# A change to a kernel

A Trainium2 kernel in raw Bass. Each change is traced through the code before it is run; then its result is given, and at the end why.

## The inputs

From the reference program:

~~~python
kernel_name = 'mk_adaln_d4_jaxref_r8_15a42c'
~~~

The reference program's inputs, by name, type and shape:

~~~text
L0_attn_x: float32 [16, 256, 256]
L0_attn_log_decay: float32 [16]
L0_attn_Wq: float32 [256, 256]
L0_attn_Wk: float32 [256, 256]
L0_attn_Wv: float32 [256, 256]
L0_attn_Wo: float32 [256, 256]
L0_attn_Wg1: float32 [256, 16]
L0_attn_Wg2: float32 [16, 256]
L0_attn_norm_w: float32 [256]
L0_ffn_lut: float32 [16]
L0_ffn_gate_idx: int32 [688, 256]
L0_ffn_up_idx: int32 [688, 256]
L0_ffn_down_idx: int32 [256, 688]
L0_c: float32 [16, 256]
L0_wmod: float32 [256, 1536]
L1_attn_Wq: float32 [256, 256]
L1_attn_Wk: float32 [256, 256]
L1_attn_Wv: float32 [256, 256]
L1_attn_Wo: float32 [256, 256]
L1_attn_lq1: float32 [8]
L1_attn_lk1: float32 [8]
L1_attn_lq2: float32 [8]
L1_attn_lk2: float32 [8]
L1_ffn_gate_w: float32 [8, 256]
L1_ffn_expert_w: float32 [8, 256, 256]
L1_ffn_expert_b: float32 [8, 256]
L1_c: float32 [16, 256]
L1_wmod: float32 [256, 1536]
L2_attn_B: float32 [128, 256]
L2_attn_C: float32 [256, 128]
L2_attn_D: float32 [256]
L2_ffn_weight: float32 [256, 256]
L2_ffn_lora_A: float32 [8, 16, 256]
L2_ffn_lora_B: float32 [8, 256, 16]
L2_ffn_router_w: float32 [8, 256]
L2_c: float32 [16, 256]
L2_wmod: float32 [256, 1536]
L3_attn_w_qkv: float32 [256, 768]
L3_attn_w_out: float32 [256, 256]
L3_attn_decay_param: float32 [16]
L3_ffn_select_weight: float32 [8, 256, 8]
L3_ffn_select_mean_diff: float32 [8, 256]
L3_ffn_imp_center: float32 [8]
L3_ffn_imp_slope: float32 [8]
L3_ffn_lora_update: float32 [8, 256, 8]
L3_ffn_lora_degen: float32 [8, 256, 8]
L3_ffn_bias_w: float32 [8, 256]
L3_ffn_debias_w: float32 [8, 256]
L3_c: float32 [16, 256]
L3_wmod: float32 [256, 1536]
~~~

## The kernel

This version passes the check below. Parts that the changes do not touch are left out, as marked.

~~~python
import math
from contextlib import ExitStack
import numpy as np
import concourse.bass as bass
from concourse import mybir
F32 = mybir.dt.float32
F32R = mybir.dt.float32r
BF16 = mybir.dt.bfloat16
I32 = mybir.dt.int32
ALU = mybir.AluOpType
ACT = mybir.ActivationFunctionType
AX = mybir.AxisListType
P = 128
B = 16
T = 256
TT = T // P
D = 256
KH = D // P
# ... lines 19 to 21 left out
HEADS = 16
HD = D // HEADS
# ... lines 24 to 30 left out
E = 8
NS = 64
# ... lines 33 to 52 left out
        self.sem, self.base, self.per = sem, base, per
# ... lines 54 to 60 left out
class Signals:
    def __init__(self, sig):
        self.stat_raw, self.stat, self.rstd_raw, self.rstd, self.xn = \
            sig("stat_raw"), sig("stat"), sig("rstd_raw"), sig("rstd"), sig("xn")
        self.xT, self.h, self.hfree, self.y, self.x = \
            sig("xT"), sig("h"), sig("hfree"), sig("y"), sig("x")
        self.acc, self.acc0, self.att, self.ax = \
            sig("acc"), sig("acc0"), sig("att"), sig("ax")
        self.bias_ps, self.clip, self.den_ps, self.e, self.ed = \
# ... lines 70 to 77 stand in the diff
        self.max_ps, self.mparts, self.ms, self.msplit, self.mx = \
            sig("max_ps"), sig("mparts"), sig("ms"), sig("msplit"), sig("mx")
        self.n_ps, self.num, self.o, self.oT, self.og = \
            sig("n_ps"), sig("num"), sig("o"), sig("oT"), sig("og")
        self.ogT, self.ogT_ps, self.oms, self.otok_ps, self.p_ps = \
            sig("ogT"), sig("ogT_ps"), sig("oms"), sig("otok_ps"), sig("p_ps")
        self.bits, self.leaf, self.tree = sig("bits"), sig("leaf"), sig("tree")
        self.parts, self.pick, self.picked, self.prob, self.pv = \
            sig("parts"), sig("pick"), sig("picked"), sig("prob"), sig("pv")
        self.q, self.q_ps, self.qs, self.rden = sig("q"), sig("q_ps"), sig("qs"), sig("rden")
        self.rl, self.rn, self.rn_raw, self.rt, self.scan = \
            sig("rl"), sig("rn"), sig("rn_raw"), sig("rt"), sig("scan")
        self.score, self.se_ps, self.split, self.sq, self.state = \
            sig("score"), sig("se_ps"), sig("split"), sig("sq"), sig("state")
        self.state_ps, self.sumk, self.tk, self.u, self.unit_ps = \
            sig("state_ps"), sig("sumk"), sig("tk"), sig("u"), sig("unit_ps")
        self.v, self.v_ps, self.wx, self.wx_ps, self.y1 = \
            sig("v"), sig("v_ps"), sig("wx"), sig("wx_ps"), sig("y1")
# ... lines 96 to 103 stand in the diff
    for i in range(first, lo):
        slot(Idx(None, i))
    with eng.Fori(lo // 2, hi // 2) as r:
        slot(Idx(r * 2, 0))
        slot(Idx(r * 2, 1))
    for i in range(hi, last + 1):
        slot(Idx(None, i))
def layout(**inputs):
# ... lines 112 to 114 left out
    two = lambda w: np.ascontiguousarray(w.reshape(KH, P, -1).transpose(1, 0, 2))
# ... lines 116 to 118 left out
    ident = np.eye(P, dtype=f)
# ... lines 120 to 147 left out
    out["ident_b"] = ident.astype(bf)
    out["later4"] = np.ascontiguousarray(np.broadcast_to(low.T[:, None], (P, 4, P))).astype(bf)
    out["earlier4"] = np.ascontiguousarray(np.broadcast_to(low[:, None], (P, 4, P))).astype(bf)
    out["no_max"] = np.zeros((3, 16, T), bf)
    out["l1_we"] = np.ascontiguousarray(a["L1_ffn_expert_w"].reshape(E, KH, P, D).transpose(2, 1, 0, 3))
    out["l1_gw"], out["l1_eb"] = two(a["L1_ffn_gate_w"].T), a["L1_ffn_expert_b"]
    out["l2_la"], out["l2_w"] = two(a["L2_ffn_lora_A"].reshape(P, D).T), two(a["L2_ffn_weight"].T)
    out["l2_rw"] = two(a["L2_ffn_router_w"].T)
# ... lines 156 to 172 stand in the diff
    ctx = ExitStack()
    with ctx:
        def sem(name):
            return ctx.enter_context(nc.semaphore(name))
        taken = {}
        def sb(name, shape, dt=F32, stack=ctx):
            taken[stack] = taken.get(stack, 0) + math.prod(shape[1:]) * (2 if dt == BF16 else 4)
            return stack.enter_context(nc.sbuf_tensor(name, shape, dt))
        common = ["stat_raw", "stat", "rstd_raw", "rstd", "xn", "xT", "h", "hfree", "y", "x"]
        per_phase = {
# ... lines 183 to 187 left out
            "L1_ffn": {"logit_ps": 1, "lcopy": 1, "rt": 16, "ed": 1, "e": 1, "g": 1, "gT_ps": 1, "gT": 1,
                       "bias_ps": 1, "acc0": 1, "unit_ps": 7, "acc": 16, "h_hi": 1, "h_lo": 1},
            "L2_ffn": {"logit_ps": 1, "lcopy": 1, "rt": 16, "ed": 1, "e": 1, "g": 1, "gT_ps": 1, "gT": 1,
                       "wx_ps": 1, "wx": 1, "ax": 1, "y_ps": 1},
            "L1_attn": {"q_ps": 1, "k_ps": 1, "q": 1, "k": 1, "v": 1, "split": 2, "parts": 1, "max_ps": 24, "max": 24,
                        "msplit": 6, "mparts": 2, "mT_ps": 2, "mT": 2, "score": 24, "prob": 24, "pv": 8, "oT": 8,
                        "otok_ps": 4, "rl": 4, "u": 4, "att": 1, "sq": 1, "ms": 1, "rn_raw": 1, "rn": 1, "og": 1,
                        "ogT_ps": 1, "ogT": 1, "y_ps": 1},
# ... lines 196 to 202 stand in the diff
        names = common + sorted({n for d in per_phase.values() for n in d})
        sems = {n: sem(n) for n in names}
        ga_in = [sem("ga_in0"), sem("ga_in1")]
        base = {n: 0 for n in names}
        sigs = []
        for p in range(first, last):
            per = {n: 1 for n in common} | per_phase.get(PHASES[p], {})
            sigs.append(Signals(lambda n: Sig(sems[n], base[n], per.get(n, 0))))
# ... lines 211 to 224 left out
        X = sb("X", [P, B, TT, D])
        ident = sb("ident", [P, P])
# ... lines 227 to 229 left out
        hT = [sb(f"hT{i}", [P, KH, T]) for i in range(2)]
# ... lines 231 to 250 left out
        PS = ctx.enter_context(nc.psum_tensor("PS", [P, 8, 512], F32))
        half_set = sem("half_set")
        setup = {n: sem("set_" + n) for n in ("exp", "wo", "decay", "pads", "dexp", "dsum", "ddec",
                                                    "we_hi", "we_lo", "lut_step", "f_ps", "f_step", "f_set", "a_zero", "a_wo", "a_dot", "a_exp", "a_lam",
                                                    "a_pad", "a_one")}
        wbuf = lambda n, shape, k=2, dt=F32: [sb(f"{n}{i}", shape, dt, work) for i in range(k)]
        work = ExitStack()
        we_lo = sb("we_lo", [P, KH, E, D], F32, work)
        work.close()
        work = ExitStack()
        l1_we = sb("l1_we", [P, KH, E, D], F32, work)
        l1_gw = sb("l1_gw", [P, KH, E], F32, work)
        l1_eb = sb("l1_eb", [E, D], F32, work)
        l1_acc = wbuf("l1_acc", [P, TT, D])
        work.close()
        work = ExitStack()
        l2_la, l2_w = sb("l2_la", [P, KH, P], F32, work), sb("l2_w", [P, KH, D], F32, work)
        l2_rw, l2_lb = sb("l2_rw", [P, KH, E], F32, work), sb("l2_lb", [P, D], F32, work)
        l2_sel = sb("l2_sel", [E, P], F32, work)
        l2_ax = wbuf("l2_ax", [P, T])
# ... lines 271 to 289 stand in the diff
        l2_dd_set = sem("l2_dd_set")
        ffn_size = max(taken[w] for w in taken if w is not ctx)
        beyond = ffn_size - 4 * (2 * KH * INTER + FT * D)
        work = ExitStack()
        wmod = [sb(f"wmod{i}", [P, KH, SECTIONS * D], F32, work) for i in range(LAYERS)]
        g_out = [sb(f"g_out{i}", [B, 2, D], F32, work) for i in range(LAYERS)]
        work.close()
        work = ExitStack()
# ... lines 298 to 304 left out
        work = ExitStack()
# ... lines 306 to 328 left out
        gate = wbuf("l0_gate", [P, TT, D])
        work.close()
        work = ExitStack()
# ... lines 332 to 354 left out
        before = taken[work] + 9 * 1024 - here
        work = ExitStack()
        sb("before", [P, before // 4], F32, work)
        act_sb, hid = wbuf("l0f_act", [P, T], 3), wbuf("l0f_hid", [P, T], 3)
# ... lines 359 to 362 left out
        work = ExitStack()
# ... lines 364 to 367 left out
        work = ExitStack()
# ... lines 369 to 375 left out
        l3_sk, l3_kv, l3_skv, l3_qs = (sb("l3_" + n, [P, KH, T], F32, work) for n in ("sk", "kv", "skv", "qs"))
# ... lines 377 to 405 left out
        def ln_rstd(pool, pl, s, b):
# ... lines 407 to 409 left out
            pool.tensor_tensor(rs[b.par][:, :], mv[b.par][:, :, 1], eps[:, 0:TT], ALU.add).then_inc(s.rstd_raw.sem, 1)
# ... lines 411 to 429 left out
        def modulate(act, pl, s, b):
            sub = first + pl
            act.wait_ge(*s.xT(b))
            if has(pl, b - 2):
                act.wait_ge(*s.hfree(b - 2))
            for kh in range(KH):
                last_ = act.activation(hT[b.par][:, kh, :], PS[:, 0, kh * T:(kh + 1) * T], ACT.Identity,
                                       bias=modT[:, sub, 0, kh, bass.ds(b.n, 1)],
# ... lines 438 to 450 left out
        def add_to_x(pool, pl, s, b):
            pool.wait_ge(*s.y(b))
            pool.tensor_tensor(xb(b), xb(b), y_sb[b.par][:, :, :], ALU.add).then_inc(s.x.sem, 1)
# ... lines 454 to 469 left out
        def ahead(step, eng, pl, i, k):
            b = i + k
            if b.reg is not None or b.off < B:
                if b.ok and (b.reg is not None or b.off >= begun.get((step, pl), 0)):
                    step(eng, pl, sigs[pl], b)
            elif i.off < B and pl + 1 < len(sigs) and b.off - B < depth(step, pl + 1):
                step(eng, pl + 1, sigs[pl + 1], Idx(None, b.off - B))
                begun[step, pl + 1] = b.off - B + 1
# ... lines 478 to 482 left out
        def mod_tensor(pe):
            pe.wait_ge(const_in, 16 * n_const)
            pe.wait_ge(M["silu"], 1)
            for i in range(LAYERS):
# ... lines 487 to 494 left out
                for sub in range(2):
                    for c in range(2):
                        for m in range(KH):
                            at = ((sub * 2 + c) * KH + m) * B
# ... lines 499 to 511 left out
        def mod_vector(dve):
            for i in range(LAYERS):
# ... lines 514 to 526 left out
                dve.scalar_tensor_tensor(g_out[i][:, :, :], twice, -1.0, size, ALU.add, ALU.mult).then_inc(M["ga"], 1)
# ... lines 528 to 531 left out
                dve.tensor_scalar(to[:, :, 1, :], cols[:, :, 1, :], 1.0, None, ALU.add).then_inc(M["col"], 1)
                if i == 0:
                    early(ln_stats, dve)
                    early(ln_apply, dve)
                    if first == 0:
                        dve.wait_ge(setup["exp"], 1)
                        dve.tensor_tensor(l0_decay[:, :, :], l0_decay[:, :, :],
                                          causal[:, :].unsqueeze(1).broadcast_to([P, HEADS, T]), ALU.mult).then_inc(setup["decay"], 1)
# ... lines 540 to 545 left out
        def bank(i, rows=P):
            return PS[0:rows, i, :]
        JOBS = [(m, r, first_) for m in range(KH) for first_ in (True, False) for r in range(4)]
        N_JOBS = len(JOBS)
        def l0a_tensor(pe, pl, s):
# ... lines 551 to 559 left out
            def project_q(b):
                pe.wait_ge(*s.h(b))
                if (b - 1).ok:
                    pe.wait_ge(*s.gate(b - 1))
# ... lines 564 to 580 left out
            def project_g1(b):
# ... lines 582 to 584 left out
                last_.then_inc(s.hfree.sem, 1)
            def project_gate(b):
# ... lines 587 to 591 left out
                last_.then_inc(s.gate_ps.sem, 1)
# ... lines 593 to 643 left out
            def out(b):
# ... lines 645 to 649 left out
                last_.then_inc(s.y_ps.sem, 1)
# ... lines 651 to 686 left out
        def l0a_scalar(act, pl, s):
# ... lines 688 to 698 left out
            def slot(i):
# ... lines 700 to 710 left out
                if i.ok:
# ... lines 712 to 718 left out
                    act.wait_ge(*s.hfree(i))
                    if d.ok:
                        act.wait_ge(*s.gate_ps(d))
                    act.activation(g1T[i.par][:, :], PS[0:HD, 2, 0:T], ACT.Copy).then_inc(s.kg.sem, 1)
# ... lines 723 to 930 left out
        def l0f_vector(dve, pl, s):
# ... lines 932 to 938 left out
            def slot(i):
# ... lines 940 to 942 left out
                if i.ok:
                    for m in range(FT):
# ... lines 945 to 950 left out
                        dve.tensor_tensor(hid[m % 3][0:r, :], act_sb[m % 3][0:r, :], PS[0:r, 1 + m % 3, T:2 * T],
                                          ALU.mult).then_inc(s.hid.sem, 1)
                        if m == 0 and (i - 2).ok:
                            dve.wait_ge(*s.y_ps(i - 2))
                        if m == 0:
                            ahead(ln_apply, dve, pl, i, 1)
                        dve.wait_ge(*s.hid(i, m + 1))
                        split_hi(dve, hid_parts[i.par][0:r, 0, m, :], hid[m % 3][0:r, :]).then_inc(s.hid_hi.sem, 1)
                        if m == 4 and (i + 1).ok:
                            high_bits(i + 1)
                if (i - 1).ok:
                    dve.wait_ge(*s.y_ps(i - 1))
                    gated(dve, pl, s, i - 1, bank(4).rearrange("p (t d) -> p t d", t=TT))
            slots(dve, slot, -2, (4, 14), B)
        def l0f_pool(pool, pl, s):
# ... lines 966 to 970 left out
            def slot(i):
                ahead(ln_rstd, pool, pl, i, 2)
                if i.ok:
                    for m in range(FT):
                        r = rows_of(m)
                        pool.wait_ge(*s.hid_hi(i, m + 1))
                        pool.tensor_tensor(hid_parts[i.par][0:r, 1, m, :].bitcast(F32R), hid[m % 3][0:r, :], hid_parts[i.par][0:r, 0, m, :],
                                           ALU.subtract).then_inc(s.hid_lo.sem, 1)
# ... lines 979 to 987 left out
        def l3a_tensor(pe, pl, s):
# ... lines 989 to 999 left out
            def denominators(b):
# ... lines 1001 to 1003 left out
                for t in range(TT):
                    for m in range(KH):
                        at = t * HEADS + m * (P // HD)
# ... lines 1007 to 1018 left out
            def out(b):
# ... lines 1020 to 1026 left out
                last_.then_inc(s.y_ps.sem, 1)
# ... lines 1028 to 1042 left out
        def l3a_scalar(act, pl, s):
# ... lines 1044 to 1046 left out
            def elu_parts(i, n, ps, done):
                act.wait_ge(*ps(i))
# ... lines 1049 to 1059 left out
            def slot(i):
                if i.ok:
                    elu_parts(i, 0, s.q_ps, s.eq)
                    elu_parts(i, 1, s.k_ps, s.ek)
                    act.wait_ge(*s.hfree(i))
# ... lines 1065 to 1071 left out
        def l3a_vector(dve, pl, s):
            memory_free(dve, pl)
            def features(i, n, done, ready):
# ... lines 1075 to 1078 left out
                dve.scalar_tensor_tensor(l3_qk[n][:, :, :].rearrange("p k t -> p (k t)"), l3_e[n][:, :], 1.0, l3_r[n][:, :],
                                         ALU.min, ALU.add).then_inc(done.sem, 1)
            def over_den(b):
# ... lines 1082 to 1087 left out
                dve.reciprocal(den, den).then_inc(s.rden.sem, 1)
            def slot(i):
# ... lines 1090 to 1101 left out
                if (i - 2).ok:
                    dve.wait_ge(*s.y_ps(i - 2))
# ... lines 1104 to 1118 left out
            dve.tensor_scalar(l3_dec[:, :], l3_dec[:, :], 1.0, None, ALU.add).then_inc(setup["dsum"], 1)
            dve.wait_ge(setup["dsum"], 1)
            dve.reciprocal(l3_dec[:, :], l3_dec[:, :]).then_inc(setup["ddec"], 1)
            dve.wait_ge(setup["ddec"], 1)
            slots(dve, slot, -2, (6, 14), B + 1)
        def l3a_pool(pool, pl, s):
            memory_free(pool, pl)
            def slot(i):
                ahead(ln_rstd, pool, pl, i, 2)
                if i.ok:
# ... lines 1129 to 1140 left out
                    if (b - 2).ok:
                        pool.wait_ge(*s.y_ps(b - 2))
# ... lines 1143 to 1164 left out
        def route(dve, pl, s, b):
            n = [0]
            def link(ins):
                n[0] += 1
                ins.then_inc(s.rt.sem, 1)
# ... lines 1170 to 1178 left out
            dve.tensor_tensor(rt_d[:, :], rt_m[:, 1, :], rt_m[:, 0, :], ALU.subtract).then_inc(s.ed.sem, 1)
# ... lines 1180 to 1185 left out
            dve.tensor_tensor(rt_g[b.par][:, :, :], rt_o[:, 0], rt_o[:, 1], ALU.add).then_inc(s.g.sem, 1)
        def route_exp(act, pl, s, b):
            act.wait_ge(*s.ed(b))
            if PHASES[first + pl] == "L3_ffn":
                act.activation(l3_ee[:, :, :], l3_ez[:, :, :], ACT.Exp).then_inc(s.e.sem, 1)
            else:
                act.activation(rt_e[:, :], rt_d[:, :], ACT.Exp).then_inc(s.e.sem, 1)
        def gates_T(pe, pl, s, b, bk):
            pe.wait_ge(*s.g(b))
            if (b - 1).ok:
                pe.wait_ge(*s.gT(b - 1))
            for t in range(TT):
                last_ = pe.transpose(PS[0:E, bk, t * P:(t + 1) * P], rt_g[b.par][:, t, :], ident[:, :])
            last_.then_inc(s.gT_ps.sem, 1)
        def gates_T_copy(act, pl, s, b, bk):
            act.wait_ge(*s.gT_ps(b))
            act.activation(rt_gT[:, :], PS[0:E, bk, 0:T], ACT.Copy).then_inc(s.gT.sem, 1)
        def l1f_tensor(pe, pl, s):
# ... lines 1204 to 1206 left out
            def slot(i):
                b = i
                if b.ok:
                    for u in range(8):
# ... lines 1211 to 1220 left out
                        last_.then_inc((s.hfree if u == 7 else s.unit_ps).sem, 1)
# ... lines 1222 to 1254 left out
        def l1f_vector(dve, pl, s):
# ... lines 1256 to 1261 left out
            dve.tensor_tensor(we_lo[:, :, :, :].bitcast(F32R), l1_we[:, :, :, :], we_hi[:, :, :, :], ALU.subtract).then_inc(setup["we_lo"], 1)
            def high_bits(b):
                dve.wait_ge(*s.h(b))
                if (b - 2).ok:
                    dve.wait_ge(*s.hfree(b - 2))
                split_hi(dve, h_parts[b.par][:, 0], hT[b.par][:, :, :]).then_inc(s.h_hi.sem, 1)
            def slot(i):
# ... lines 1269 to 1271 left out
                if b.ok:
                    n = 0
                    for q in range(4):
                        for e in range(2):
                            for t in range(TT):
                                if n == 0:
                                    dve.wait_ge(*s.acc0(b))
                                if e == 0:
                                    u = 2 * q + t
                                    if u == 7:
                                        dve.wait_ge(*s.hfree(b))
# ... lines 1283 to 1287 left out
                                dve.scalar_tensor_tensor(l1_acc[b.par][:, t, :], bank(1 + (2 * q + t) % 4)[:, e * D:(e + 1) * D],
                                                         rt_g[b.par][:, t, x_:x_ + 1], l1_acc[b.par][:, t, :],
                                                         ALU.mult, ALU.add).then_inc(s.acc.sem, 1)
# ... lines 1291 to 1318 left out
        def l2f_tensor(pe, pl, s):
            psum_free(pe, pl)
            pe.wait_ge(w_in[5], 16 * len(weights[5]))
            def slot(i):
# ... lines 1323 to 1341 left out
                if b.ok:
# ... lines 1343 to 1346 left out
                    last_.then_inc(s.y_ps.sem, 1)
                if i.ok:
                    for kh in range(KH):
                        last_ = pe.matmul(bank(1)[:, 0:T], l2_la[:, kh, :], h[:, kh, :], start=kh == 0, stop=kh == 1)
                    last_.then_inc(s.hfree.sem, 1)
# ... lines 1352 to 1367 left out
        def l2f_vector(dve, pl, s):
            memory_free(dve, pl)
            def slot(i):
# ... lines 1371 to 1374 left out
                if b.ok:
                    dve.wait_ge(*s.wx(b))
                    dve.wait_ge(*s.hfree(b))
                    if (b - 2).ok:
                        dve.wait_ge(*s.y_ps(b - 2))
                    dve.tensor_tensor(l2_ax[b.par][:, :], bank(1)[:, 0:T], l2_wx[:, :], ALU.mult).then_inc(s.ax.sem, 1)
                ahead(ln_stats, dve, pl, i, 2)
                if b.ok:
                    dve.wait_ge(*s.y_ps(b))
                    gated(dve, pl, s, b, PS[:, 3 + 2 * b.par:5 + 2 * b.par, 0:D])
            slots(dve, slot, -2, (4, 14), B)
# ... lines 1386 to 1397 stand in the diff
                    pe.wait_ge(*s.h(i))
# ... lines 1399 to 1435 stand in the diff
                    for t in range(TT):
# ... lines 1437 to 1464 stand in the diff
                    route_exp(act, pl, s, i - 1)
# ... lines 1466 to 1476 stand in the diff
            slots(act, slot, -1, (4, 14), B + 1)
# ... lines 1478 to 1518 stand in the diff
                    if (b - 1).ok:
                        dve.wait_ge(*s.y_ps(b - 1))
                    dve.tensor_tensor(l3_zz[:, :], PS[0:NS + E, 7, 0:T], l3_mx[b.par][:, :], ALU.mult).then_inc(s.zz.sem, 1)
                if (i - 1).ok:
                    b = i - 1
                    n = [0]
                    def link(ins):
                        n[0] += 1
                        ins.then_inc(s.tk.sem, 1)
# ... lines 1528 to 1532 left out
                    dve.tensor_scalar(l3_oms[b.par][:, :], rt_m[:, 0, :], -1.0, 1.0, ALU.mult, ALU.add).then_inc(s.oms.sem, 1)
                    dve.tensor_tensor(rt_g[b.par][:, :, :], rt_o[:, 0], rt_m[:, 0, :].unsqueeze(2).broadcast_to([P, TT, E]),
                                      ALU.mult).then_inc(s.g.sem, 1)
                if (i - 2).ok:
                    b = i - 2
                    dve.wait_ge(*s.y_ps(b))
                    if (b - 1).ok:
                        dve.wait_ge(*s.y(b - 1))
                    for t in range(TT):
                        dve.scalar_tensor_tensor(l3_y1[:, t, :], l3_ht[b.par][:, t, :], l3_oms[b.par][:, t:t + 1],
                                                 bank(4)[:, t * D:(t + 1) * D], ALU.mult, ALU.add).then_inc(s.y1.sem, 1)
# ... lines 1544 to 1562 left out
        def l1a_tensor(pe, pl, s):
# ... lines 1564 to 1579 left out
            def project_v(b, t):
# ... lines 1581 to 1585 left out
                if t == TT - 1:
                    last_.then_inc(s.hfree.sem, 1)
# ... lines 1588 to 1653 left out
            def values(b, gg):
# ... lines 1655 to 1659 left out
                at = gg % 2 * T
# ... lines 1661 to 1687 left out
            def out(b):
# ... lines 1689 to 1693 left out
                last_.then_inc(s.y_ps.sem, 1)
# ... lines 1695 to 1733 left out
        def l1a_scalar(act, pl, s):
# ... lines 1735 to 1737 left out
            def copy_maxT(b, half_):
# ... lines 1739 to 1741 left out
                act.activation(maxT[half_][:, :], PS[0:48, 1, :].bitcast(BF16)[:, 0:T], ACT.Copy).then_inc(s.mT.sem, 1)
# ... lines 1743 to 1757 left out
            def slot(i):
                if (i + 1).ok:
                    for n, ps, done, scale in ((1, s.k_ps, s.k, 1.0), (0, s.q_ps, s.q, QK_SCALE)):
                        act.wait_ge(*ps(i + 1))
# ... lines 1762 to 1776 left out
                if (i + 1).ok:
                    act.wait_ge(*s.hfree(i + 1))
# ... lines 1779 to 1793 left out
        def l1a_vector(dve, pl, s):
# ... lines 1795 to 1800 left out
            dve.tensor_reduce(lam[:, 0:2], lam_p[:, :, :], AX.X, ALU.add).then_inc(setup["a_dot"], 1)
# ... lines 1802 to 1805 left out
            def maxima(b, gg):
                for n in range(3):
# ... lines 1808 to 1813 left out
                    dve.tensor_reduce(to, src, AX.X, ALU.max, negate=True).then_inc(s.max.sem, 1)
            def by_token(b):
                for n in range(4):
# ... lines 1817 to 1820 left out
                    dve.reciprocal(rl_, o[:, :, HD]).then_inc(s.rl.sem, 1)
                    dve.wait_ge(*s.rl(b, n + 1))
                    dve.tensor_tensor(l1_t[:, qt, 16 * gh:16 * gh + 16, :], o[:, :, 0:HD],
                                      rl_.unsqueeze(2).broadcast_to([P, 16, HD]), ALU.mult).then_inc(s.u.sem, 1)
            def subtract(b):
# ... lines 1826 to 1829 left out
            def slot(i):
                ahead(ln_stats, dve, pl, i, 3)
                for k in range(8):
# ... lines 1833 to 1838 left out
                    if (i - 1).ok:
# ... lines 1840 to 1842 left out
                        if k == 5:
                            dve.wait_ge(*s.sq(b))
                            dve.tensor_reduce(l1_ms[:, :], l1_sq[:, :, :], AX.X, ALU.add).then_inc(s.ms.sem, 1)
# ... lines 1846 to 1850 left out
                if (i - 1).ok:
                    dve.wait_ge(*s.y_ps(i - 1))
# ... lines 1853 to 1870 left out
        def l1a_pool(pool, pl, s):
# ... lines 1872 to 1875 left out
            def split_qk(b):
                pool.wait_ge(*s.q(b))
                pool.wait_ge(*s.k(b))
                pool.tensor_tensor(qk_rest[:, :, :], qk32[:, :, :], qk_parts[b.par][:, 0, :, :], ALU.subtract).then_inc(s.split.sem, 1)
                pool.wait_ge(*s.split(b, 1))
                pool.tensor_tensor(qk_parts[b.par][:, 1, :, :], qk_rest[:, :, :], zero[:, :].unsqueeze(1).broadcast_to([P, 2, KH * T]), ALU.add).then_inc(s.split.sem, 1)
# ... lines 1882 to 1884 left out
            def split_max(b, half_):
# ... lines 1886 to 1894 left out
                pool.tensor_tensor(part(0), m, nil, ALU.add).then_inc(s.msplit.sem, 1)
                pool.wait_ge(*s.msplit(b, 3 * half_ + 1))
                pool.tensor_tensor(rest, m, part(0), ALU.subtract).then_inc(s.msplit.sem, 1)
                pool.wait_ge(*s.msplit(b, 3 * half_ + 2))
                pool.tensor_tensor(part(1), rest, nil, ALU.add).then_inc(s.msplit.sem, 1)
                pool.wait_ge(*s.msplit(b, 3 * half_ + 3))
                pool.tensor_tensor(part(2), rest, part(1), ALU.subtract).then_inc(s.mparts.sem, 1)
            def slot(i):
# ... lines 1903 to 1907 left out
                if (i - 1).ok:
                    b = i - 1
                    pool.wait_ge(*s.att(b))
                    pool.tensor_tensor(l1_sq[:, :, :], l1_att[:, :, :], l1_att[:, :, :], ALU.mult).then_inc(s.sq.sem, 1)
                    pool.wait_ge(*s.ms(b))
                    pool.tensor_tensor(l1_ms[:, :], l1_ms[:, :], eps_sum1[:, 0:TT * HEADS], ALU.add).then_inc(s.rn_raw.sem, 1)
# ... lines 1914 to 1927 left out
        def l1a_stack_sync(sp, pl, s, i):
# ... lines 1929 to 1934 left out
            for pr in range(2):
# ... lines 1936 to 1942 left out
                sp.dma_start(QS[i.par][r0:r0 + 3, :, pr, :], ins["no_max"]).then_inc(stack_in[i.par], 16)
# ... lines 1944 to 1954 left out
        def l2a_tensor(pe, pl, s):
# ... lines 1956 to 1958 left out
            def slot(i):
# ... lines 1960 to 1968 left out
                if b.ok:
# ... lines 1970 to 1978 left out
                    last_.then_inc(s.hfree.sem, 1)
            slots(pe, slot, -1, (2, 14), B - 1)
        def l2a_scalar(act, pl, s):
            memory_free(act, pl)
            def slot(i):
                if i.ok:
                    act.wait_ge(*s.state_ps(i))
                    if has(0, i - 2):
                        act.wait_ge(*s.hfree(i - 2))
                    act.activation(l2_st[i.par][:, :], PS[:, 1, 0:T], ACT.Tanh).then_inc(s.state.sem, 1)
                ahead(modulate, act, pl, i, 1)
            slots(act, slot, -1, (2, 14), B - 1)
        def l2a_vector(dve, pl, s):
# ... lines 1992 to 1996 left out
            def slot(i):
                ahead(ln_stats, dve, pl, i, 2)
                ahead(ln_apply, dve, pl, i, 1)
                if i.ok:
                    dve.wait_ge(*s.hfree(i))
# ... lines 2002 to 2016 left out
        rows = lambda x: x.partition_broadcast(P)
        tables = [(l0_ld[:, :], rows(ins["l0_ld"])), (l0_age[:, :], ins["l0_age"]), (causal[:, :], ins["causal"])]
        weights = {0: [(l0_w[n][:, :, :], ins["l0_w" + n]) for n in "qkvo"] + [
            (l0_wg1[:, :, :], ins["l0_wg1"]), (l0_wg2[:, :], ins["l0_wg2"]), (rank[:, :, :], ins["rank"]),
            (l0_nw[:, :], ins["l0_nw"]), (l0_side[:, :], ins["l0_side"]), (l0_lut[:, :], rows(ins["l0_lut"]))],
            1: [],
            2: [(l1_w[n][:, :, :], ins["l1_w" + n]) for n in "qkvo"] + [
                (lam_v[:, :, :, :], rows(ins["lam_v"])), (ident_b[:, :], ins["ident_b"]), (later4[:, :, :], ins["later4"]),
                (earlier4[:, :, :], ins["earlier4"])],
# ... lines 2026 to 2035 stand in the diff
        @block.sync
        def _(sp):
            for to, src in consts:
                sp.dma_start(to, src).then_inc(const_in, 16)
            for i in range(LAYERS):
                sp.dma_start(wmod[i][:, :, :], ins["wmod"][i].rearrange("(k p) n -> p k n", p=P)).then_inc(wmod_in[i], 16)
                if i == 0 and first == 0:
                    for to, src in tables:
                        sp.dma_start(to, src).then_inc(table_in, 16)
                if i == 1:
                    sp.dma_start(X[:, 0:4], ins["x"][0:4].rearrange("b t p d -> p b t d")).then_inc(x_in[0], 16)
# ... lines 2047 to 2053 left out
            if first == 0:
                sp.wait_ge(M["col_ps"], LAYERS)
                sp.dma_start(l0_idx[:, :, :], ins["l0_idx"].rearrange("p (b n) -> p b n", b=B)).then_inc(idx_in, 16)
            sp.dma_start(X[:, 4:B], ins["x"][4:B].rearrange("b t p d -> p b t d")).then_inc(x_in[1], 16)
# ... lines 2058 to 2111 left out
def declare_and_build(nc, arrays, first=0, last=8):
    ins = {k[3:]: nc.dram_tensor(k, v.shape, mybir.dt.from_np(v.dtype), kind="ExternalInput").ap() for k, v in arrays.items()}
# ... lines 2114 to 2123 left out
~~~

## The check

Each version is built for the chip and then run in the instruction-level simulator with its race detector on. The run must end, and the outputs must be finite and agree with the reference within bounds. A version can fail by a data race, a semaphore race, a deadlock, NaN or inf, wrong values, a read of memory that it has not written, or a refusal by the build. The simulator fills memory that was never written with NaN and refuses most reads of bytes that still belong to an earlier tile. The race detector takes semaphore waits and drains, with what follows from them, as order. Queue order serves between TensorE's matmuls and transposes, except in the row-tile case below; on another engine it does not order a compute instruction's write after an earlier compute instruction's read, whatever the distance. It also counts as data races, when nothing orders them, two engines on one PSUM bank and 32-partition quadrant, reads included; two matmuls from different row tiles of one tiling mode into one bank and quadrant; and two Pool instructions in which different Q7 cores both read or both write the same 16 partitions, the cores being counted from each operand's start partition. A wait on an engine's compute instruction covers its earlier compute instructions. Most reads of SBUF or PSUM bytes last written under another tensor's name are refused, padding included.

## Change 1, to the kernel above

~~~diff
--- before.py
+++ after.py
@@ -70,8 +70,8 @@
             sig("bias_ps"), sig("clip"), sig("den_ps"), sig("e"), sig("ed")
         self.ek, self.eq, self.g, self.gT, self.gT_ps = \
             sig("ek"), sig("eq"), sig("g"), sig("gT"), sig("gT_ps")
-        self.gate, self.gate_ps, self.hid, self.hsq, self.ht = \
-            sig("gate"), sig("gate_ps"), sig("hid"), sig("hsq"), sig("ht")
+        self.gate, self.gate_ps, self.hid, self.hs, self.ht = \
+            sig("gate"), sig("gate_ps"), sig("hid"), sig("hs"), sig("ht")
         self.htok_ps, self.k, self.k_ps, self.kg = sig("htok_ps"), sig("k"), sig("k_ps"), sig("kg")
         self.lcopy, self.logit_ps, self.mT, self.mT_ps, self.max = \
             sig("lcopy"), sig("logit_ps"), sig("mT"), sig("mT_ps"), sig("max")
@@ -96,8 +96,7 @@
         self.kv = sig("kv")
         self.wide, self.wide_ps = sig("wide"), sig("wide_ps")
         self.h_hi, self.h_lo, self.hid_hi, self.hid_lo = sig("h_hi"), sig("h_lo"), sig("hid_hi"), sig("hid_lo")
-        self.y_ps, self.z, self.zT_ps, self.zr, self.zz = \
-            sig("y_ps"), sig("z"), sig("zT_ps"), sig("zr"), sig("zz")
+        self.y_ps, self.zr, self.zz = sig("y_ps"), sig("zr"), sig("zz")
 def slots(eng, slot, first, steady, last):
     lo, hi = steady
     assert lo % 2 == 0 and hi % 2 == 0 and hi > lo
@@ -156,17 +155,13 @@
     out["l2_lb"] = np.ascontiguousarray(a["L2_ffn_lora_B"].transpose(0, 2, 1)).reshape(P, D)
     out["l2_sel"] = (np.arange(E)[:, None] == k[None, :] // (P // E)).astype(f)
     rows = lambda w: w.transpose(1, 0, 2).reshape(D, NS)
-    out["l3_sw"] = two(rows(a["L3_ffn_select_weight"]))
-    out["l3_up"] = two(np.concatenate([rows(a["L3_ffn_lora_update"]), np.zeros((D, E), f)], 1))
-    out["l3_md"], out["l3_db"], out["l3_mdr"] = two(a["L3_ffn_select_mean_diff"].T), two(a["L3_ffn_debias_w"].T), a["L3_ffn_select_mean_diff"]
-    out["l3_cs"] = np.stack([a["L3_ffn_imp_center"], a["L3_ffn_imp_slope"]], 1)
+    out["l3_us"] = two(np.concatenate([rows(a["L3_ffn_lora_update"]), rows(a["L3_ffn_select_weight"])], 1))
+    out["l3_md"], out["l3_db"] = two(a["L3_ffn_select_mean_diff"].T), two(a["L3_ffn_debias_w"].T)
+    out["l3_cs"] = np.stack([a["L3_ffn_imp_center"], a["L3_ffn_imp_slope"]])
     out["l3_dg"] = np.concatenate([a["L3_ffn_lora_degen"].transpose(0, 2, 1).reshape(NS, D), a["L3_ffn_bias_w"]])
     blk = (np.arange(NS)[:, None] // (NS // E) == np.arange(E)[None, :]).astype(f)
-    out["l3_blk"] = np.concatenate([blk, np.zeros((P - NS, E), f)])
-    out["l3_own"] = np.concatenate([blk, np.zeros((E, E), f)])
+    out["l3_blk"] = np.concatenate([blk, blk])
     out["l3_e72"] = np.ascontiguousarray(np.concatenate([blk, np.eye(E, dtype=f)]).T)
-    out["l3_tail"] = (np.arange(NS + E) >= NS).astype(f)[:, None]
-    out["l3_one"] = np.ones((P, E), f)
     out["rank"] = np.broadcast_to(np.arange(E, 0, -1).astype(f), (P, TT, E)).copy()
     return {"in_" + k: v for k, v in out.items()}
 def build(nc, ins, y_out, first=0, last=8):
@@ -196,7 +191,7 @@
             "L3_attn": {"q_ps": 1, "k_ps": 1, "q": 1, "k": 1, "eq": 1, "ek": 1, "v": 1, "kv": 1, "scan": 1, "sumk": 1,
                         "num": 1, "qs": 1, "den_ps": 1, "clip": 1, "rden": 1, "wide": 1, "wide_ps": 1, "o": 1,
                         "y_ps": 1},
-            "L3_ffn": {"p_ps": 1, "htok_ps": 1, "hsq": 1, "sq": 1, "mx": 1, "ht": 1, "n_ps": 1, "zr": 3, "z": 1, "zT_ps": 1,
+            "L3_ffn": {"p_ps": 1, "htok_ps": 1, "hs": 2, "sq": 1, "mx": 1, "ht": 1, "n_ps": 1, "zr": 6,
                        "tk": 7, "ed": 1, "e": 1, "g": 1, "oms": 1, "gT_ps": 1, "gT": 1, "se_ps": 1, "zz": 1, "y_ps": 1, "y1": 2},
             "L2_attn": {"state_ps": 1, "state": 1},
         }
@@ -271,19 +266,17 @@
         l2_wx = sb("l2_wx", [P, T], F32, work)
         work.close()
         work = ExitStack()
-        l3_sw, l3_up = sb("l3_sw", [P, KH, NS], F32, work), sb("l3_up", [P, KH, NS + E], F32, work)
-        l3_md, l3_db, l3_m2 = (sb("l3_" + n, [P, KH, E], F32, work) for n in ("md", "db", "m2"))
-        l3_mdr, l3_mdsq = sb("l3_mdr", [E, D], F32, work), sb("l3_mdsq", [E, D], F32, work)
-        l3_cs, l3_md2 = sb("l3_cs", [E, 2], F32, work), sb("l3_md2", [E, 1], F32, work)
+        l3_us = sb("l3_us", [P, KH, P], F32, work)
+        l3_md, l3_db, l3_m2, l3_mdsq = (sb("l3_" + n, [P, KH, E], F32, work) for n in ("md", "db", "m2", "mdsq"))
+        l3_cs, l3_md2 = sb("l3_cs", [P, 2, E], F32, work), sb("l3_md2", [P, E], F32, work)
         l3_dg = sb("l3_dg", [NS + E, D], F32, work)
         l3_e72 = sb("l3_e72", [E, NS + E], F32, work)
-        l3_blk, l3_own = sb("l3_blk", [P, E], F32, work), sb("l3_own", [NS + E, E], F32, work)
-        l3_tail, l3_one = sb("l3_tail", [NS + E, 1], F32, work), sb("l3_one", [P, E], F32, work)
-        l3_g1, l3_g0 = sb("l3_g1", [NS, E], F32, work), sb("l3_g0", [NS + E, E], F32, work)
-        l3_c1, l3_c0 = sb("l3_c1", [NS, 1], F32, work), sb("l3_c0", [NS + E, 1], F32, work)
-        l3_hsq, l3_sq = sb("l3_hsq", [P, KH, T], F32, work), sb("l3_sq", [P, T], F32, work)
+        l3_blk, l3_ones = sb("l3_blk", [P, E], F32, work), sb("l3_ones", [P, P], F32, work)
+        l3_g01, l3_c01 = sb("l3_g01", [P, E], F32, work), sb("l3_c01", [P, 1], F32, work)
+        l3_sq = sb("l3_sq", [P, T], F32, work)
+        l3_h2, l3_hs = wbuf("l3_h2", [P, TT, D]), wbuf("l3_hs", [P, TT])
         l3_mx, l3_ht, l3_oms = wbuf("l3_mx", [NS + E, T]), wbuf("l3_ht", [P, TT, D]), wbuf("l3_oms", [P, TT])
-        l3_n, l3_z, l3_zz = sb("l3_n", [E, T], F32, work), sb("l3_z", [E, T], F32, work), sb("l3_zz", [NS + E, T], F32, work)
+        l3_n, l3_zz = sb("l3_n", [P, TT, E], F32, work), sb("l3_zz", [NS + E, T], F32, work)
         l3_ez, l3_ee, l3_y1 = sb("l3_ez", [P, TT, E], F32, work), sb("l3_ee", [P, TT, E], F32, work), sb("l3_y1", [P, TT, D], F32, work)
         work.close()
         lut_lo = sb("lut_lo", [P, 2 * KH * INTER + FT * D])
@@ -1386,12 +1379,25 @@
         def l3f_tensor(pe, pl, s):
             psum_free(pe, pl)
             pe.wait_ge(w_in[7], 16 * len(weights[7]))
+            pe.wait_ge(setup["f_step"], 1)
             for kh in range(KH):
-                pe.matmul(PS[0:NS, 7, 0:E], l3_sw[:, kh, :], l3_md[:, kh, :], start=kh == 0, stop=kh == 1)
-            for kh in range(KH):
-                last_ = pe.matmul(PS[0:NS + E, 7, 8:8 + E], l3_up[:, kh, :], l3_db[:, kh, :], start=kh == 0, stop=kh == 1)
+                pe.matmul(PS[:, 6, 0:E], l3_ones[:, :], l3_mdsq[:, kh, :], start=kh == 0, stop=kh == 1)
+            for c, w in ((0, l3_db), (E, l3_md)):
+                for kh in range(KH):
+                    last_ = pe.matmul(PS[:, 7, c:c + E], l3_us[:, kh, :], w[:, kh, :], start=kh == 0, stop=kh == 1)
             last_.then_inc(setup["f_ps"], 1)
             pe.wait_ge(setup["f_set"], 1)
+            def distances(b):
+                pe.wait_ge(*s.sq(b))
+                if (b - 1).ok:
+                    pe.wait_ge(*s.zr(b - 1, 4))
+                for t in range(TT):
+                    pe.matmul(bank(3)[:, t * E:(t + 1) * E], l3_sq[NS:P, t * P:(t + 1) * P], l3_blk[NS:P, :], start=True, stop=True)
+                for t in range(TT):
+                    for kh in range(KH):
+                        last_ = pe.matmul(bank(3)[:, (TT + t) * E:(TT + t + 1) * E], hT[b.par][:, kh, t * P:(t + 1) * P],
+                                          l3_m2[:, kh, :], start=kh == 0, stop=kh == 1)
+                last_.then_inc(s.hfree.sem, 1)
             def slot(i):
                 h = hT[i.par]
                 if i.ok:
@@ -1399,37 +1405,25 @@
                     if (i - 1).ok:
                         pe.wait_ge(*s.mx(i - 1))
                     for kh in range(KH):
-                        pe.matmul(PS[0:NS, 1, 0:T], l3_sw[:, kh, :], h[:, kh, :], start=kh == 0, stop=kh == 1)
-                    for kh in range(KH):
-                        last_ = pe.matmul(PS[0:NS + E, 1, T:2 * T], l3_up[:, kh, :], h[:, kh, :], start=kh == 0, stop=kh == 1)
+                        last_ = pe.matmul(PS[:, 1, 0:T], l3_us[:, kh, :], h[:, kh, :], start=kh == 0, stop=kh == 1)
                     last_.then_inc(s.p_ps.sem, 1)
-                if (i - 2).ok:
-                    gates_T(pe, pl, s, i - 2, 6)
-                if i.ok:
                     if (i - 1).ok:
                         pe.wait_ge(*s.ht(i - 1))
                     for t in range(TT):
                         for kh in range(KH):
                             last_ = pe.transpose(bank(2)[:, t * D + kh * P:t * D + (kh + 1) * P], h[:, kh, t * P:(t + 1) * P], ident[:, :])
                     last_.then_inc(s.htok_ps.sem, 1)
+                if (i - 2).ok:
+                    gates_T(pe, pl, s, i - 2, 6)
                 ahead(ln_transpose, pe, pl, i, 1)
+                if i.ok:
+                    distances(i)
                 if (i - 2).ok:
                     b = i - 2
                     pe.wait_ge(*s.gT(b))
                     if (b - 1).ok:
                         pe.wait_ge(*s.zz(b - 1))
                     pe.matmul(PS[0:NS + E, 7, 0:T], l3_e72[:, :], rt_gT[:, :], start=True, stop=True).then_inc(s.se_ps.sem, 1)
-                if (i - 1).ok:
-                    b = i - 1
-                    pe.wait_ge(*s.z(b))
-                    if (b - 1).ok:
-                        pe.wait_ge(*s.ed(b - 1))
-                    for t in range(TT):
-                        last_ = pe.matmul(bank(5)[:, t * E:(t + 1) * E], l3_z[:, t * P:(t + 1) * P], ident[0:E, 0:E],
-                                          start=True, stop=True)
-                    last_.then_inc(s.zT_ps.sem, 1)
-                if (i - 2).ok:
-                    b = i - 2
                     pe.wait_ge(*s.zz(b))
                     if (b - 1).ok:
                         pe.wait_ge(*s.y1(b - 1))
@@ -1437,28 +1431,22 @@
                         last_ = pe.matmul(bank(4)[:, t * D:(t + 1) * D], l3_zz[:, t * P:(t + 1) * P], l3_dg[:, :],
                                           start=True, stop=True)
                     last_.then_inc(s.y_ps.sem, 1)
-                if i.ok:
-                    pe.wait_ge(*s.sq(i))
-                    if (i - 1).ok:
-                        pe.wait_ge(*s.z(i - 1))
-                    pe.matmul(PS[0:E, 3, 0:T], l3_blk[:, :], l3_sq[:, :], start=True, stop=True)
-                    for kh in range(KH):
-                        pe.matmul(PS[0:E, 3, T:2 * T], l3_one[:, :], l3_hsq[:, kh, :], start=kh == 0, stop=False)
-                    for kh in range(KH):
-                        last_ = pe.matmul(PS[0:E, 3, T:2 * T], l3_m2[:, kh, :], h[:, kh, :], start=False, stop=kh == 1)
-                    last_.then_inc(s.hfree.sem, 1)
             slots(pe, slot, -1, (4, 14), B + 1)
         def l3f_scalar(act, pl, s):
             memory_free(act, pl)
             act.wait_ge(setup["f_set"], 1)
             def slot(i):
                 if i.ok:
-                    act.wait_ge(*s.h(i))
+                    act.wait_ge(*s.p_ps(i))
                     if (i - 1).ok:
                         act.wait_ge(*s.hfree(i - 1))
-                    act.activation(l3_hsq[:, :, :], hT[i.par][:, :, :], ACT.Square)
-                    act.wait_ge(*s.p_ps(i))
-                    act.activation(l3_sq[0:NS, :], PS[0:NS, 1, 0:T], ACT.Square, bias=l3_c1[:, 0:1]).then_inc(s.sq.sem, 1)
+                    act.activation(l3_sq[NS:P, :], PS[NS:P, 1, 0:T], ACT.Square, bias=l3_c01[NS:P, 0:1]).then_inc(s.sq.sem, 1)
+                    act.wait_ge(*s.htok_ps(i))
+                    if (i - 2).ok:
+                        act.wait_ge(*s.zr(i - 2, 2))
+                    for t in range(TT):
+                        act.activation(l3_h2[i.par][:, t, :], bank(2)[:, t * D:(t + 1) * D], ACT.Square,
+                                       accum_out=l3_hs[i.par][:, t:t + 1]).then_inc(s.hs.sem, 1)
                 if (i - 2).ok:
                     gates_T_copy(act, pl, s, i - 2, 6)
                 if (i - 1).ok:
@@ -1466,11 +1454,10 @@
                 if i.ok:
                     if (i - 2).ok:
                         act.wait_ge(*s.zz(i - 2))
-                    act.activation(l3_mx[i.par][:, :], PS[0:NS + E, 1, T:2 * T], ACT.Identity, bias=l3_c0[:, 0:1])\
+                    act.activation(l3_mx[i.par][0:NS, :], PS[0:NS, 1, 0:T], ACT.Identity, bias=l3_c01[0:NS, 0:1])\
                        .then_inc(s.mx.sem, 1)
                 ahead(modulate, act, pl, i, 1)
                 if i.ok:
-                    act.wait_ge(*s.htok_ps(i))
                     if (i - 2).ok:
                         act.wait_ge(*s.y1(i - 2))
                     act.activation(l3_ht[i.par][:, :, :].rearrange("p t d -> p (t d)"), bank(2), ACT.Copy).then_inc(s.ht.sem, 1)
@@ -1478,41 +1465,44 @@
         def l3f_vector(dve, pl, s):
             memory_free(dve, pl)
             dve.wait_ge(w_in[7], 16 * len(weights[7]))
+            f = setup["f_step"]
+            dve.memset(l3_ones[:, :], 1.0)
+            for i in range(2):
+                dve.memset(l3_mx[i][NS:NS + E, :], 1.0)
+            dve.tensor_tensor(l3_mdsq[:, :, :], l3_md[:, :, :], l3_md[:, :, :], ALU.mult)
+            dve.tensor_scalar(l3_m2[:, :, :], l3_md[:, :, :], -2.0, None, ALU.mult).then_inc(f, 1)
             dve.wait_ge(setup["f_ps"], 1)
-            f = setup["f_step"]
-            dve.memset(l3_sq[NS:P, :], 0.0)
-            dve.tensor_tensor(l3_g1[:, :], PS[0:NS, 7, 0:E], l3_blk[0:NS, :], ALU.mult)
-            dve.tensor_tensor(l3_g0[:, :], PS[0:NS + E, 7, 8:8 + E], l3_own[:, :], ALU.mult)
-            dve.tensor_tensor(l3_mdsq[:, :], l3_mdr[:, :], l3_mdr[:, :], ALU.mult)
-            dve.tensor_scalar(l3_m2[:, :, :], l3_md[:, :, :], -2.0, None, ALU.mult).then_inc(f, 1)
-            dve.wait_ge(f, 1)
-            dve.tensor_reduce(l3_c1[:, :], l3_g1[:, :], AX.X, ALU.add, negate=True)
-            dve.tensor_reduce(l3_c0[:, :], l3_g0[:, :], AX.X, ALU.add, negate=True)
-            dve.tensor_reduce(l3_md2[:, :], l3_mdsq[:, :], AX.X, ALU.add).then_inc(f, 1)
+            dve.tensor_copy(l3_md2[:, :], PS[:, 6, 0:E])
+            for r, c in ((slice(0, NS), 0), (slice(NS, P), E)):
+                last_ = dve.tensor_tensor(l3_g01[r, :], PS[r, 7, c:c + E], l3_blk[r, :], ALU.mult)
+            last_.then_inc(f, 1)
             dve.wait_ge(f, 2)
-            dve.tensor_tensor(l3_c0[:, :], l3_c0[:, :], l3_tail[:, :], ALU.add).then_inc(setup["f_set"], 1)
+            dve.tensor_reduce(l3_c01[:, :], l3_g01[:, :], AX.X, ALU.add, negate=True).then_inc(setup["f_set"], 1)
             dve.wait_ge(setup["f_set"], 1)
+            every = lambda row: row.unsqueeze(1).broadcast_to([P, TT, E])
             def slot(i):
                 ahead(ln_apply, dve, pl, i, 1)
                 if (i - 1).ok:
                     b = i - 1
+                    ps = lambda at: bank(3)[:, at * TT * E:(at + 1) * TT * E].rearrange("p (t e) -> p t e", t=TT)
                     dve.wait_ge(*s.hfree(b))
-                    dve.tensor_scalar(l3_n[:, :], PS[0:E, 3, T:2 * T], l3_md2[:, 0:1], None, ALU.add).then_inc(s.zr.sem, 1)
+                    dve.tensor_tensor(l3_n[:, :, :], ps(1), every(l3_md2[:, :]), ALU.add).then_inc(s.zr.sem, 1)
                     dve.wait_ge(*s.zr(b, 1))
-                    dve.reciprocal(l3_n[:, :], l3_n[:, :]).then_inc(s.zr.sem, 1)
+                    dve.wait_ge(*s.hs(b, 2))
+                    dve.tensor_tensor(l3_n[:, :, :], l3_n[:, :, :], l3_hs[b.par][:, :].unsqueeze(2).broadcast_to([P, TT, E]),
+                                      ALU.add).then_inc(s.zr.sem, 1)
                     dve.wait_ge(*s.zr(b, 2))
-                    dve.tensor_tensor(l3_n[:, :], l3_n[:, :], PS[0:E, 3, 0:T], ALU.mult).then_inc(s.zr.sem, 1)
+                    dve.reciprocal(l3_n[:, :, :], l3_n[:, :, :]).then_inc(s.zr.sem, 1)
                     dve.wait_ge(*s.zr(b, 3))
-                    if (b - 1).ok:
-                        dve.wait_ge(*s.zT_ps(b - 1))
-                    dve.tensor_scalar(l3_z[:, :], l3_n[:, :], l3_cs[:, 0:1], l3_cs[:, 1:2], ALU.subtract, ALU.mult).then_inc(s.z.sem, 1)
-                if (i - 1).ok:
-                    b = i - 1
-                    dve.wait_ge(*s.zT_ps(b))
+                    dve.tensor_tensor(l3_n[:, :, :], l3_n[:, :, :], ps(0), ALU.mult).then_inc(s.zr.sem, 1)
+                    dve.wait_ge(*s.zr(b, 4))
+                    dve.tensor_tensor(l3_n[:, :, :], l3_n[:, :, :], every(l3_cs[:, 0, :]), ALU.subtract).then_inc(s.zr.sem, 1)
+                    dve.wait_ge(*s.zr(b, 5))
+                    dve.tensor_tensor(l3_n[:, :, :], l3_n[:, :, :], every(l3_cs[:, 1, :]), ALU.mult).then_inc(s.zr.sem, 1)
+                    dve.wait_ge(*s.zr(b, 6))
                     if (b - 1).ok:
                         dve.wait_ge(*s.e(b - 1))
-                    dve.tensor_scalar(l3_ez[:, :, :].rearrange("p t e -> p (t e)"), bank(5)[:, 0:TT * E], -1.0, 88.0,
-                                      ALU.mult, ALU.min).then_inc(s.ed.sem, 1)
+                    dve.tensor_scalar(l3_ez[:, :, :], l3_n[:, :, :], -1.0, 88.0, ALU.mult, ALU.min).then_inc(s.ed.sem, 1)
                 if (i - 2).ok:
                     b = i - 2
                     dve.wait_ge(*s.se_ps(b))
@@ -2026,10 +2016,9 @@
             3: [(l1_we[:, :, :, :], ins["l1_we"]), (l1_gw[:, :, :], ins["l1_gw"]), (l1_eb[:, :], ins["l1_eb"])],
             5: [(l2_la[:, :, :], ins["l2_la"]), (l2_w[:, :, :], ins["l2_w"]), (l2_rw[:, :, :], ins["l2_rw"]),
                 (l2_lb[:, :], ins["l2_lb"]), (l2_sel[:, :], ins["l2_sel"])],
-            7: [(l3_sw[:, :, :], ins["l3_sw"]), (l3_up[:, :, :], ins["l3_up"]), (l3_md[:, :, :], ins["l3_md"]),
-                (l3_db[:, :, :], ins["l3_db"]), (l3_mdr[:, :], ins["l3_mdr"]), (l3_cs[:, :], ins["l3_cs"]), (l3_dg[:, :], ins["l3_dg"]),
-                (l3_blk[:, :], ins["l3_blk"]), (l3_own[:, :], ins["l3_own"]), (l3_e72[:, :], ins["l3_e72"]),
-                (l3_tail[:, :], ins["l3_tail"]), (l3_one[:, :], ins["l3_one"])],
+            7: [(l3_us[:, :, :], ins["l3_us"]), (l3_md[:, :, :], ins["l3_md"]), (l3_db[:, :, :], ins["l3_db"]),
+                (l3_cs[:, :, :], rows(ins["l3_cs"])), (l3_dg[:, :], ins["l3_dg"]), (l3_blk[:, :], ins["l3_blk"]),
+                (l3_e72[:, :], ins["l3_e72"])],
             6: [(l3_wqkv[:, :, :], ins["l3_wqkv"]), (l3_wo[:, :, :], ins["l3_wo"]), (l3_head[:, :], ins["l3_head"]),
                 (l3_dec[:, :], ins["l3_dec"])],
             4: [(l2_b[:, :, :], ins["l2_b"]), (l2_c[:, :], ins["l2_c"]), (l2_d[:, :], ins["l2_d"])]}
~~~

### Trace

1. The hunks, in order.
   - Signals: `hsq` becomes `hs`; `z` and `zT_ps` go.
   - Layout: up and select weights merge into `l3_us`; `l3_cs` becomes [2,E]; `l3_blk` is doubled; `mdr`, `own`, `tail` and `one` go.
   - Counts: `hs` 2, `zr` 6.
   - Buffers: `l3_us`, `l3_ones`, `l3_g01`, `l3_c01`, `l3_h2`, `l3_hs`, token-major `l3_n`; `l3_mdsq` and `l3_md2` reshaped.
   - Tensor: setup in banks 6 and 7, new `distances` in bank 3, one projection in bank 1, bank 5 dropped, `gates_T` after the transposes.
   - Scalar: Square of rows 64:128, two Squares with `accum_out`, `l3_mx` rows 0:64 only.
   - Vector: new setup, six-step `zr` chain.
   - Weights: list 7 shortened to seven entries.

2. Shapes. `l3_us` has 64+64=128 columns, so the projection fills PS[0:128,1,0:256]: rows 0:64 are up, 64:128 select. Setup column 0 holds `l3_us`^T·db, column 8 `l3_us`^T·md. `l3_g01` takes rows 0:64 from column 0 and rows 64:128 from column 8, each times `l3_blk`, whose halves are both blk. The negated sum gives the old c0 and c1. The old tail added 1 on rows 64:72; `dve.memset(l3_mx[i][NS:NS + E, :], 1.0)` supplies it for both buffers.

3. Setup order. DVE squares md, fills `l3_ones` and increments `f_step` to 1. PE waits for 1, writes banks 6 and 7, increments `f_ps`. DVE waits `f_ps`, reads both and raises `f_step` to 2, which it waits on before reducing into `l3_c01`. Could another increment satisfy PE's wait for 1? The second follows `f_ps`, which follows that wait. `f_set` then releases PE and ACT, after DVE's bank 6 and 7 reads. The body of `psum_free` is left out; it precedes these writes.

4. Are unwritten bytes read? `l3_sq` loses its zero memset, but its only reader is `l3_sq[NS:P, ...]`, exactly the rows ACT writes. `l3_mx` rows 0:64 come from ACT, 64:72 from the memset. `l3_cs` is [P,2,E], filled by a partition broadcast of [2,E]. `l3_md2` is copied from all 128 rows of bank 6. Every byte read has a writer.

5. Bank 3. The first two matmuls have K=64 starting at partition 64, output columns 0:8 and 8:16; the next two groups have K=128, columns 16:24 and 24:32. Does this mix row tiles of one mode? The K=64 pair shares one row tile, and K=128 is another mode. Each group stops before the next start, so clearing the bank's bits harms nothing: the Trainium skill's PSUM page says clearing the bits leaves data intact. DVE reads `ps(1)` at zr 1 and `ps(0)` at zr 4. PE's `distances(b)` waits `zr(b-1, 4)`, DVE waits `hfree(b)`. For b=1 PE waits for base+4, after both reads of b=0; later zr steps leave bank 3 alone. No conflict.

6. Values. The chain is -2h·m + md2, then + `l3_hs`, reciprocal, times the select sum, minus centre, times slope, then min(-n, 88). `l3_hs` is the row sum over 256 columns of token-major h squared, from bank 2 columns t*256. That matches the old formula transposed, so bank 5's transpose is not needed.

7. ACT buffers. `l3_sq` is overwritten after `hfree(i-1)`, covering PE's read. The Squares wait `htok_ps(i)` and `zr(i-2, 2)`; the latter is the DVE read of `l3_hs[par]`, and DVE had itself waited `hs(b, 2)`, so the old `l3_h2` write is ordered too. Two increments per b match count 2: b=0 gives 2, b=7 gives 16, b=15 gives 32 above base. The next bank 2 overwrite waits `ht(i-1)`, whose Copy follows the Squares on ACT. The Copy's `htok_ps` wait moved earlier in the same slot and still precedes it. The bank 1 overwrite waits `mx(i-1)`, later on ACT than the sq read.

8. hT. ACT no longer reads it. PE's last read is in `distances`, carrying `hfree`; modulate of i+1 waits `hfree(i-1)`. Closed.

9. `l3_n` reuse: can zr step 1 of b overwrite it before the ez instruction of b-1 has read it? Queue order on DVE does not cover this, and `hfree(b)` leads back only to `zr(b-1, 4)`. The printed `e(b-1)` wait stands after the first write. Between the two trips stands the top-one work (`tk`, `oms`, `g`) for b-1. It consumes the ACT exponentials `l3_ee` of b-1, and `route_exp` waits `ed(b-1)`, so its wait on `e(b-1)` would cover the read. Its opening lines, 1528 to 1532, are left out, so that wait is not printed; nothing shown contradicts it. Within a trip, every in-place step waits for its predecessor, up to `zr(b, 6)`.

10. Deadlock, slot i=5.
    - PE needs `mx(4)`, `ht(4)` and `g(3)`, all from slot 4 work, then `xn(6)`, which DVE issues first in slot 5, then `sq(5)` and `zr(4,4)`.
    - ACT gives `sq(5)` after `p_ps(5)` and `hfree(4)`.
    - DVE gives zr after `hfree(4)` and `hs(4,2)`, both from slot 4.
    - PE then issues se_ps of 3 after `gT(3)`. ACT issues that copy after the Squares, which need only `htok_ps(5)` and `zr(3,2)`.
    - DVE makes zz(3); PE makes y_ps(3). ACT's mx(5) waits `zz(3)`, its ht(5) waits `y1(3)`; both come.
    
    At i=0 the guarded waits drop; at i=16 and 17 only the b work runs and its inputs exist. No cycle.

11. Remaining PE and PSUM. `rt_gT` is overwritten after `gT_ps(b)`, issued after the previous se_ps matmul. Bank 6 holds setup sums only before `f_set`. Bank 4 waits `y1(b-1)`, bank 7 `zz(b-1)`.

12. Legality and space. VectorE takes at most one PSUM operand in each new instruction, fp32 throughout. Starts at 64 match between operands. Broadcasts are [128,2,8]. The L3 region falls from 19304 to 17828 bytes, below the L1 one (about 21.5 KB), so the maximum, and the placements derived from it, do not move.

13. Weighing. The riskiest new access is the reuse of `l3_n` across trips, closed by `route_exp`'s `act.wait_ge(*s.ed(b))` together with the unprinted wait for `e` before `l3_ee` is read. Next is the shared bank 3, closed by `pe.wait_ge(*s.zr(b - 1, 4))`. No fault is found in the printed lines; the forecast is a pass.

Verdict before the run: it passes the check (chance of passing: 84 in 100).

### Result

The version passed the check. It also gave the right result on a Trainium2 chip.

## Why change 1 passed

A near version deadlocked:

~~~text
DeadlockException: Deadlock detected!
simulate(): machine quiescent with 30 timeline(s) still parked — deadlock:
  core 0 I-18315: parked on SemWait { wait: SyncWait { sync_type: semaphore, id: 123, ant_name: Some("gT"), wait_mode: sem_ge_imm, wait_value: Some(33), wait_reg: None }, receive_overhead_ns: 29 }
  core 0 I-2358: parked on SemWait { wait: SyncWait { sync_type: semaphore, id: 101, ant_name: Some("stat"), wait_mode: sem_ge_imm, wait_value: Some(117), wait_reg: None }, receive_overhead_ns: 8 }
[cut]
~~~

From that version to this one:

~~~diff
--- before.py
+++ after.py
@@ -1442,8 +1442,4 @@
                         act.wait_ge(*s.hfree(i - 1))
                     act.activation(l3_sq[NS:P, :], PS[NS:P, 1, 0:T], ACT.Square, bias=l3_c01[NS:P, 0:1]).then_inc(s.sq.sem, 1)
-                    if (i - 2).ok:
-                        act.wait_ge(*s.zz(i - 2))
-                    act.activation(l3_mx[i.par][0:NS, :], PS[0:NS, 1, 0:T], ACT.Identity, bias=l3_c01[0:NS, 0:1])\
-                       .then_inc(s.mx.sem, 1)
                     act.wait_ge(*s.htok_ps(i))
                     if (i - 2).ok:
@@ -1454,11 +1450,16 @@
                 if (i - 2).ok:
                     gates_T_copy(act, pl, s, i - 2, 6)
+                if (i - 1).ok:
+                    route_exp(act, pl, s, i - 1)
+                if i.ok:
+                    if (i - 2).ok:
+                        act.wait_ge(*s.zz(i - 2))
+                    act.activation(l3_mx[i.par][0:NS, :], PS[0:NS, 1, 0:T], ACT.Identity, bias=l3_c01[0:NS, 0:1])\
+                       .then_inc(s.mx.sem, 1)
+                ahead(modulate, act, pl, i, 1)
                 if i.ok:
                     if (i - 2).ok:
                         act.wait_ge(*s.y1(i - 2))
                     act.activation(l3_ht[i.par][:, :, :].rearrange("p t d -> p (t d)"), bank(2), ACT.Copy).then_inc(s.ht.sem, 1)
-                if (i - 1).ok:
-                    route_exp(act, pl, s, i - 1)
-                ahead(modulate, act, pl, i, 1)
             slots(act, slot, -1, (4, 14), B + 1)
         def l3f_vector(dve, pl, s):
~~~

The order of ACT waits inside one slot is the fragile place. In slot i, `gates_T_copy(act, pl, s, i - 2, 6)` stands before `act.wait_ge(*s.zz(i - 2))`. That wait depends on the copy: the copy gives gT, PE waits for gT before the se_ps matmul, and DVE waits for se_ps before it makes zz.

The near version put the zz wait ahead of the copy, so ACT, PE and DVE waited in a ring. Its message shows a wait on gT for 33. L1_ffn and L2_ffn use 16 each, so 33 is gT of batch 0, first asked for in slot 2, where the zz wait first applies. The message does not name the engine; PE's wait before se_ps is likely. The cause of the stat wait is not shown.

The near version also put `act.wait_ge(*s.y1(i - 2))` ahead of `route_exp(act, pl, s, i - 1)`. DVE issues y1(i-2) after the top-one work for i-1, which likely needs e(i-1), so this would form a second ring; no run shows it alone. Here `route_exp` comes first. The rule comes from the code: an engine's queue is in order, so a wait must not precede the instruction on that queue that its producer needs.

The trace in hindsight. Step 10 decided it: it places the gT copy before the zz wait and follows PE to zz(3). Recounted: 19304 and 17828 bytes, 21568 for L1, and hs values 2, 16 and 32 all hold. Step 10 ends ht(5) with "both come" without placing `route_exp` ahead of the y1 wait, the order that the second likely ring turns on. Step 9 rests on left-out lines for the wait on e, and step 3 on the left-out body of `psum_free`. The result settles the `l3_n` reuse and the deadlock question for this check.

To carry over. When a change moves an activation and its wait within a slot of an in-order engine, list the instructions now behind that wait and follow the awaited semaphore back through the other engines to see whether it needs one of them.
